# A change to a kernel

A Trainium2 kernel in raw Bass. Each change is traced through the code before it is run; then its result is given, and at the end why.

## The inputs

From the reference program:

~~~python
kernel_name = 'mk_hybrid_d4_jaxref_r8_3d3d64'
~~~

The reference program's inputs, by name, type and shape:

~~~text
L0_attn_a_out: float32 [8, 512, 128]
L0_attn_a_Ww: float32 [128, 128]
L0_attn_a_Wr: float32 [128, 128]
L0_attn_a_decay: float32 [4]
L0_attn_a_log_alpha: float32 [4]
L0_attn_b_norm_w: float32 [128]
L0_attn_b_norm_b: float32 [128]
L0_attn_b_in_w: float32 [512, 128]
L0_attn_b_in_b: float32 [512]
L0_attn_b_conv_w: float32 [256, 1, 4]
L0_attn_b_conv_b: float32 [256]
L0_attn_b_xproj_w: float32 [33, 256]
L0_attn_b_A_log: float32 [16]
L0_attn_b_D: float32 [256]
L0_attn_b_out_w: float32 [128, 256]
L0_attn_b_out_b: float32 [128]
L0_ffn_router_w: float32 [8, 128]
L0_ffn_w1: float32 [8, 128, 512]
L0_ffn_b1: float32 [8, 512]
L0_ffn_w2: float32 [8, 512, 128]
L0_ffn_b2: float32 [8, 128]
L1_attn_a_Wqkv: float32 [384, 128]
L1_attn_a_bqkv: float32 [384]
L1_attn_a_Wo: float32 [128, 128]
L1_attn_a_bo: float32 [128]
L1_attn_b_W_qkv: float32 [384, 128]
L1_attn_b_b_qkv: float32 [384]
L1_attn_b_W_gate: float32 [128, 128]
L1_attn_b_b_gate: float32 [128]
L1_ffn_W1: float32 [8, 128, 512]
L1_ffn_W2: float32 [8, 512, 128]
L1_ffn_Wg: float32 [128, 8]
L1_ffn_bg: float32 [8]
L2_attn_a_w_qkv: float32 [128, 384]
L2_attn_b_norm_w: float32 [128]
L2_attn_b_W_in: float32 [128, 512]
L2_attn_b_conv_w: float32 [256, 1, 4]
L2_attn_b_conv_b: float32 [256]
L2_attn_b_W_x: float32 [256, 33]
L2_attn_b_w_dt: float32 [256]
L2_attn_b_b_dt: float32 [256]
L2_attn_b_A_log: float32 [256, 16]
L2_attn_b_D_param: float32 [256]
L2_attn_b_W_out: float32 [256, 128]
L2_ffn_Wg: float32 [128, 8]
L2_ffn_bg: float32 [8]
L2_ffn_We: float32 [8, 128, 128]
L2_ffn_be: float32 [8, 128]
L3_attn_a_W_kv: float32 [128, 32]
L3_attn_a_g_kv: float32 [32]
L3_attn_a_W_kdec: float32 [32, 128]
L3_attn_a_W_vdec: float32 [32, 128]
L3_attn_a_W_q: float32 [128, 64]
L3_attn_a_W_qdec: float32 [64, 128]
L3_attn_a_W_krope: float32 [128, 512]
L3_attn_a_W_qrope: float32 [64, 512]
L3_attn_a_W_o: float32 [128, 128]
L3_attn_b_W_in: float32 [776, 128]
L3_attn_b_conv_w: float32 [512, 1, 7]
L3_attn_b_conv_b: float32 [512]
L3_attn_b_dt_bias: float32 [4]
L3_attn_b_A_log: float32 [4]
L3_attn_b_Dp: float32 [4]
L3_attn_b_fc_D_w: float32 [4, 256]
L3_attn_b_norm_w: float32 [256]
L3_attn_b_W_out: float32 [128, 256]
L3_ffn_wqkv: float32 [2, 128, 1536]
L3_ffn_q_scale: float32 [2, 64]
L3_ffn_k_scale: float32 [2, 64]
L3_ffn_wo: float32 [2, 512, 128]
L3_ffn_ln_g: float32 [2, 128]
L3_ffn_ln_b: float32 [2, 128]
L3_ffn_w1: float32 [2, 128, 682]
L3_ffn_b1: float32 [2, 682]
L3_ffn_w2: float32 [2, 341, 128]
L3_ffn_b2: float32 [2, 128]
~~~

## The kernel

This version passes the check below. Parts that the changes do not touch are left out, as marked.

~~~python
from contextlib import ExitStack, contextmanager
from itertools import count
import concourse.bass as bass
from concourse import mybir
ALU = mybir.AluOpType
ACT = mybir.ActivationFunctionType
AX = mybir.AxisListType
F32 = mybir.dt.float32
P = 128
START = 1
BATCH = 8
T = 512
TOK = BATCH * T
SERIAL = count(1)
# ... lines 15 to 36 left out
        loaded = ctx.enter_context(nc.semaphore(f"{name}_loaded"))
# ... lines 38 to 47 left out
    def __call__(self, ins, signal=None, value=None):
# ... lines 49 to 60 left out
    tensors = {"square": ([P, TOK], F32), "wb": ([P, 2], F32), "to_row": ([P, BATCH, BATCH], F32), "from_row": ([P, BATCH, P], F32), "inverse": ([P, T], F32)}
    signals = "wb_loaded filled rows_ready mean_ready diff_ready square_ready var_ready std_ready inverse_ready spread out_ready"
    with stage(nc, name, tensors, signals) as (block, t, s):
        ps, square = g["ps"], t["square"]
        loads = [(t["wb"][:, k:k + 1], x) for k, x in enumerate((weight, bias)) if x is not None]
# ... lines 66 to 120 left out
HEADS = 16
HD = 8
KT = T // P
# ... lines 124 to 128 left out
CELL = 6 * HD
def after(b, per, k):
    return b * per + k if k > 0 else b * per
NH = HEADS
GH = NH // 2
def paired_attention(nc, g, w, kind, d):
# ... lines 135 to 137 left out
    HALVES = NH // 2
    ROWS = MAX_ROW + 3
    tensors = {"split": ([P, 3, 2, T], BF16), "rest": ([P, 2, T], F32), "qs": ([P, 2, HALVES, T], BF16), "ks": ([P, 2, HALVES, T], BF16), "negmax": ([P, KT, NH], F32),
               "maxrow": ([GH, 2, T], F32), "maxsplit": ([GH, 2, 3, T], BF16), "vaug": ([P, 2, KT, NH * CELL], F32), "pt": ([P, 2, KT, T], F32), "o": ([P, 2, T], F32),
               "sel": ([P, 4, P], F32), "sums": ([P, T], F32), "w": ([P, 3, P], F32)}
    loads = [("sel", "sel"), ("w", kind + "_w")]
    if l1:
        tensors |= {"bias": ([P, 3], F32), "wo": ([P, P], F32), "bo": ([P, 1], F32), "rows": ([P, 3, T], F32), "vturn": ([P, T], F32), "ctx": ([P, T], F32)}
# ... lines 146 to 194 left out
    signals = ("loaded pool_ready ready4 ready5 ready6 ready7 taken4 taken5 taken6 taken7 hi_ready lo_ready written first_stacked second_stacked rows_written rows_back maxes_split max_written "
               "max_stacked turned_ready exp_ready pv_done o_copied ctx_written ctx_back added pool vec")
    with stage(nc, kind, tensors, signals) as (block, t, s):
        h, x, ps = g["h"], g["x"], g["ps"]
        parts_d, maxes_d, square_d = d["parts"], d["maxes"], d["square"]
        STACKED = 16 * 2 * 2 * COMBOS
        LOADED = 16 * len(loads)
# ... lines 202 to 213 left out
            load(sp, s["loaded"], [((t[a][:, :] if len(tensors[a][0]) == 2 else t[a][:, :, :]), w[b]) for a, b in loads])
# ... lines 215 to 510 left out
def rotary_attention(nc, g, w, d):
# ... lines 512 to 514 left out
    HALVES = NH // 2
    scale = KEYED ** -0.5
    first = lambda kt: kt * P
    tensors = {"qs": ([P, 2, HALVES, T], F32), "ks": ([P, 2, HALVES, T], F32), "negmax": ([P, KT, NH], F32), "maxrow": ([GH, 2, T], F32), "vaug": ([P, 2, KT, NH * CELL], F32),
               "pt": ([P, 2, KT, T], F32), "o": ([P, 2, T], F32), "sel": ([P, 4, P], F32), "sums": ([P, T], F32), "nope": ([P, 2, T], F32), "prod": ([P, 2, 4, T], F32), "rope": ([P, 2, 2, T], F32),
               "wkv": ([P, 32], F32), "gkv": ([32, 1], F32), "wq": ([P, 64], F32), "wkdec": ([32, P], F32), "wqdec": ([64, P], F32), "wvdec": ([32, P], F32), "wkrope": ([P, 4, P], F32),
               "wqrope": ([64, 4, P], F32), "wo": ([P, P], F32), "cos": ([P, T], F32), "sin": ([P, T], F32), "masks": ([P, 2, 3, P], F32), "masksb": ([P, 2, 3, P], BF16),
               "kvc": ([32, 2, T], F32), "kvsq": ([32, T], F32), "qc": ([64, T], F32), "mean32": ([32, P], F32)}
    loads = [("sel", "sel")] + [(a, "L3a_" + a) for a in ("wkv", "gkv", "wq", "wkdec", "wqdec", "wvdec", "wkrope", "wqrope", "wo", "cos", "sin", "masks")]
# ... lines 524 to 576 left out
    signals = ("loaded pool_ready ready6 ready7 taken6 taken7 squared rooted scaled rope_made nope_written rope_written0 rope_written1 first_stacked second_stacked max_written "
               "max_stacked turned_ready exp_ready pv_done o_copied pool vec")
    with stage(nc, "L3a", tensors, signals) as (block, t, s):
        h, x, ps = g["h"], g["x"], g["ps"]
        nope_d, rope_d, row_d = d["nope"], d["rope"], d["row"]
        STACKED = 16 * 2 * 2 * 3
        LOADED = 16 * len(loads)
# ... lines 584 to 595 left out
            load(sp, s["loaded"], [(t[a][tuple(slice(None) for _ in tensors[a][0])], w[b]) for a, b in loads])
# ... lines 597 to 665 left out
                    pool.tensor_tensor(t["rope"][:, k % 2, 0, :], prod[:, 0, :], prod[:, 3, :], ALU.subtract).then_inc(s["rope_made"], 1)
                    pool.tensor_tensor(t["rope"][:, k % 2, 1, :], prod[:, 2, :], prod[:, 1, :], ALU.add).then_inc(s["rope_made"], 1)
# ... lines 668 to 888 left out
SUB = 32
HALF = BATCH // 2
# ... lines 891 to 893 left out
    tensors = {"ww": ([P, P], F32), "wr": ([P, P], F32), "tables": ([P, 12, P], F32), "cols": ([P, 4], F32), "scalars": ([P, 8], F32),
               "rk": ([P, BATCH, T + 1], F32), "v": ([P, BATCH, T], F32), "square": ([P, 2, T], F32), "o": ([P, BATCH, T], F32), "lmask": ([P, 6, P], F32), "tick": ([P, 5], F32),
               "K": pair, "R": pair, "RG": pair, "VT": pair, "KG": pair, "T": pair, "Tt": pair, "M": ([P, 2, 4, HALF, P], F32), "I": pair, "KTg": pair, "P1": pair,
               "VR": pair, "VN": pair, "S": pair, "nS": pair, "nU": pair, "Z": pair, "Y": pair}
# ... lines 898 to 900 left out
        h, x, ps = g["h"], g["x"], g["ps"]
# ... lines 902 to 907 left out
        LOADED = 16 * 4
# ... lines 909 to 951 left out
                    def each(q, bank, lhsT, rhs, start=True, stop=True, transpose=False):
                        for j in range(HALF):
                            out = ps[:, 4 * q + bank, j * P:(j + 1) * P]
                            a = t[lhsT][:, q, j, :] if isinstance(lhsT, str) else lhsT(j)
                            if transpose:
                                mm = pe.transpose(out, a, g["ident"][:, :])
                            else:
                                mm = pe.matmul(out, a, t[rhs][:, q, j, :] if isinstance(rhs, str) else rhs, start=start, stop=stop)
                        return mm
# ... lines 961 to 1062 left out
                own(vec.tensor_scalar(t["square"][:, 1, :], t["square"][:, 1, :], 1e-12, None, ALU.max))
# ... lines 1064 to 1085 left out
                                own(vec.tensor_tensor(t["T"][:, q, :, :], t["T"][:, q, :, :], full(q, 1), ALU.subtract))
# ... lines 1087 to 1118 left out
    tensors = {"in_w": ([P, 4 * P], F32), "in_b": ([P, 4], F32), "conv_w": ([P, 2, 4], F32), "conv_b": ([P, 2], F32),
               "c_w": ([P, 2, 16], F32), "D": ([P, 2], F32), "out_w": ([P, 2, P], F32), "out_b": ([P, 1], F32),
               "sixteenth": ([16, P], F32), "padded": ([P, 2, T + 3], F32), "silu_z": ([P, 2, T], F32), "conv": ([P, 2, T], F32),
               "xc": ([P, 2, T], F32), "c": ([16, T], F32), "gate": ([P, T], F32), "y": ([P, 2, T], F32), "res": ([P, T], F32)}
    with stage(nc, "l0b", tensors, "loaded pads_set sixteenth_set in_ready xi_ready z_ready conv_done xc_ready c_ready c_copied mean_ready gate_ready y_ready out_ready res_ready vec done") as (block, t, s):
        h, xn, x, ps = g["h"], g["xn"], g["x"], g["ps"]
# ... lines 1125 to 1129 left out
        LOADED = 16 * 8
# ... lines 1131 to 1203 left out
    tensors = {"w": ([P, 4 * P], F32), "bias": ([P, 4], F32), "q": ([P, 2, T], F32), "k": ([P, 2, T], F32), "v": ([P, 2, T], F32),
               "gate": ([P, 2, T], F32), "kv": ([P, T], F32), "sum": ([P, T], F32), "qg": ([P, T], F32), "one": ([P, T], F32)}
# ... lines 1206 to 1245 left out
PAIRS = LOCAL_HEADS // 2
# ... lines 1247 to 1567 left out
FF_TILES = 3
# ... lines 1569 to 1580 left out
def gated_feed_forward(nc, g, w, layer):
    tensors = {"w1": ([P, 6, P], F32), "b1": ([P, 6], F32), "w2": ([P, 3, P], F32), "b2": ([P, 1], F32), "gelu": ([P, 2, FF_TILES, T], F32)}
# ... lines 1583 to 1623 left out
def selective_scan(nc, g, w):
# ... lines 1625 to 1627 left out
    tensors = {"in_w": ([P, 4 * P], F32), "conv_w": ([P, 2, 4], F32), "conv_b": ([P, 2], F32), "x_w": ([P, 2, P], F32), "w_dt": ([P, 2], F32), "b_dt": ([P, 2], F32),
# ... lines 1629 to 1633 left out
    with stage(nc, "l2b", tensors, names) as (block, t, s):
        h, xn, x, ps = g["h"], g["xn"], g["x"], g["ps"]
        loads = [("in_w", 2), ("conv_w", 3), ("conv_b", 2), ("x_w", 3), ("w_dt", 2), ("b_dt", 2), ("A", 3), ("D", 2), ("out_w", 3), ("pick", 3)]
        LOADED = 16 * len(loads)
# ... lines 1638 to 1721 left out
        def _(vec):
# ... lines 1723 to 1726 left out
            with vec.Fori(0, BATCH) as b:
                own = Chain(vec, s["vec"], b, 22, 1)
                for k in range(2):
                    vec.wait_ge(s["in_taken"], START + b * 4 + k + 1)
                    for tap in range(4):
# ... lines 1732 to 1734 left out
                        else:
                            ins = vec.scalar_tensor_tensor(out=t["conv"][:, k, :], in0=taken, scalar=t["conv_w"][:, k, tap:tap + 1], in1=t["conv"][:, k, :],
# ... lines 1737 to 1742 left out
                rest, parts = t["rest"], t["parts"]
# ... lines 1744 to 1778 left out
EXPERTS = 8
TILES = TOK // P
HIDDEN = 512
HT = HIDDEN // P
CAPACITY = -(-3 * TOK // (2 * EXPERTS))
BLOCK = 256
BLOCKS = EXPERTS * CAPACITY // BLOCK
# ... lines 1786 to 1791 stand in the diff
    grid = [P, TILES, EXPERTS]
    flat = [P, TILES]
    tensors = {"w": ([P, EXPERTS], F32), "bias": (grid, F32), "logits": (grid, F32), "order": (grid, F32), "hot": (grid, F32), "hot2": (grid, F32), "a": (grid, F32),
               "top": (flat, F32), "top2": (flat, F32), "rank": (flat, F32), "sum": (flat, F32), "share": (grid, F32),
               "parts": ([P, TILES, 3, EXPERTS], BF16), "identb": ([P, P], BF16)}
    with stage(nc, name, tensors, "loaded route_cleared logits_ready vec exp_wanted exp_ready shares_ready turned") as (block, t, s):
# ... lines 1798 to 1803 left out
        def _(pool):
            for half in route:
                pool.memset(half[:, :], 0.0).then_inc(s["route_cleared"], 1)
            pool.tensor_copy(t["identb"][:, :], g["ident"][:, :]).then_inc(s["route_cleared"], 1)
        @block.tensor
        def _(pe):
# ... lines 1810 to 1812 left out
            mm.then_inc(s["logits_ready"], 1)
            pe.wait_ge(s["shares_ready"], START + 1)
            pe.wait_ge(s["route_cleared"], START + len(route) + 1)
            for n in range(TILES):
                mm = pe.matmul(ps[0:3 * EXPERTS, n // 4, (n % 4) * P:(n % 4 + 1) * P], t["parts"][:, n, :, :].rearrange("p k e -> p (k e)"), t["identb"][:, :], start=True, stop=True)
                if n % 4 == 3:
                    mm.then_inc(s["turned"], 1)
        @block.scalar
        def _(act):
            act.wait_ge(s["exp_wanted"], START + 1)
            act.activation(t["a"][:, :, :], t["a"][:, :, :], ACT.Exp).then_inc(s["exp_ready"], 1)
            act.wait_ge(s["route_cleared"], START + len(route) + 1)
            for n in range(BATCH):
                act.wait_ge(s["turned"], START + n + 1)
# ... lines 1827 to 1829 left out
        def _(vec):
# ... lines 1831 to 1838 left out
            vec.wait_ge(s["logits_ready"], START + 1)
# ... lines 1840 to 1845 left out
            vec.wait_ge(s["exp_ready"], START + 1)
# ... lines 1847 to 1852 left out
            share, parts = t["share"][:, :, :], t["parts"]
# ... lines 1854 to 1857 left out
def expert_weights(nc, w, name, biases):
    shapes = {"up": [P, EXPERTS, HIDDEN], "down": [P, EXPERTS, HIDDEN]}
    pairs = [("up", w[name + "_w1"]), ("down", w[name + "_w2"])]
# ... lines 1861 to 1864 left out
def sent_experts(nc, g, w, weights, kind, func):
    capacity = kind == "L0"
    name = kind + "e"
    grid, flat, major = [P, TILES, EXPERTS], [P, TILES], [P, EXPERTS, TILES]
# ... lines 1869 to 1889 stand in the diff
        ahead, loaded, LOADED = weights
        t = ahead | own
        LOADED_HERE = 16 * len(loads)
# ... lines 1893 to 1909 stand in the diff
            pool.memset(t["upto"][:, :], 1.0).then_inc(s["made"], 1)
            pool.memset(t["run"][:, :, :], 1.0).then_inc(s["made"], 1)
# ... lines 1912 to 1938 stand in the diff
                if k >= 5:
                    pe.wait_ge(s["rows_ready"], START + k - 4)
                for i in range(4):
                    n = 4 * k + i
                    mm = pe.transpose(ps[:, 3 + k % 5, half(i)], h[:, n * P:(n + 1) * P], g["ident"][:, :])
                mm.then_inc(s["rows_turned"], 1)
            pe.wait_ge(s["loaded"], START + LOADED_HERE)
            for n in range(TILES):
                mm = pe.matmul(ps[:, 0, n * EXPERTS:(n + 1) * EXPERTS], h[:, n * P:(n + 1) * P], t["wr"][:, :], start=True, stop=True)
            mm.then_inc(s["logits_ready"], 1)
            for k in range(2):
                turn_rows(k)
            pe.wait_ge(s["pool_ready"], START + 2)
            pe.wait_ge(s["hot_ready"], START + 1)
            hot = t["hot"][:, :, :].rearrange("p n e -> p (n e)")
            pe.matmul(ps[:, 1, 0:TILES * EXPERTS], t["upto"][:, :], hot, start=True, stop=True)
            pe.matmul(ps[:, 2, 0:TILES * EXPERTS], t["all"][:, :], hot, start=True, stop=True).then_inc(s["counts_ready"], 1)
            for k in range(2, 8):
                turn_rows(k)
            pe.wait_ge(loaded, LOADED)
            def weight(j, k, f):
                if capacity:
                    return t[("up", "down")[k]][:, j * BLOCK // CAPACITY, f * P:(f + 1) * P]
                return t["taken"][:, j % STAGED, k, f * P:(f + 1) * P]
            def turn_in(j):
                pe.wait_ge(s[f"slots{j // PER}"], START + 16)
# ... lines 1965 to 1971 stand in the diff
                    pe.wait_ge(s["weights_taken"], START + 2 * j + 1)
                pe.wait_ge(s["turned_ready"], START + j + 1)
                if j >= 2:
                    pe.wait_ge(s["act_ready"], START + 2 * (j - 1))
                for f in range(HT):
                    mm = pe.matmul(ps[:, 2 + 2 * (j % 2) + f // 2, f % 2 * BLOCK:(f % 2 + 1) * BLOCK], weight(j, 0, f), t["turned"][:, j % 2, :], start=True, stop=True)
                    if f % 2:
                        mm.then_inc(s["up_ready"], 1)
            def down(j):
                if not capacity:
                    pe.wait_ge(s["weights_taken"], START + 2 * j + 2)
                pe.wait_ge(s["act_ready"], START + 2 * j + 2)
                if j:
                    pe.wait_ge(s["eo_ready"], START + j)
                for f in range(HT):
                    mm = pe.matmul(ps[:, 6, 0:BLOCK], weight(j, 1, f), t["act"][:, j % 2, f, :], start=(f == 0), stop=(f == HT - 1))
                mm.then_inc(s["down_done"], 1)
            def turn_out(j):
                pe.wait_ge(s["eo_ready"], START + j + 1)
                if j:
                    pe.wait_ge(s["back_ready"], START + j)
                for i in range(2):
                    mm = pe.transpose(ps[:, 7, half(i)], t["eo"][:, j % 2, half(i)], g["ident"][:, :])
                mm.then_inc(s["out_turned"], 1)
            turn_in(0)
            turn_in(1)
            for j in range(BLOCKS + 2):
# ... lines 1999 to 2002 left out
                if 1 <= j <= BLOCKS:
                    down(j - 1)
                if j + 2 < BLOCKS:
                    turn_in(j + 2)
            for k in range(BATCH):
# ... lines 2008 to 2029 stand in the diff
                for k in range(2):
                    act.wait_ge(s["up_ready"], START + 2 * j + k + 1)
                    bank = 2 + 2 * (j % 2) + k
                    if capacity:
                        e = j * BLOCK // CAPACITY
                        act.activation(t["act"][:, j % 2, 2 * k, :], ps[:, bank, 0:BLOCK], func, bias=t["b1"][:, e, 2 * k:2 * k + 1])
# ... lines 2036 to 2041 stand in the diff
            counts = lambda bank: ps[:, bank, 0:TILES * EXPERTS].rearrange("p (n e) -> p n e", e=EXPERTS)
            by_expert = lambda bank: ps[:, bank, 0:TILES * EXPERTS].rearrange("p (n e) -> p e n", e=EXPERTS)
            line = lambda a: t[a][:, :, :].rearrange("p e n -> p (e n)")
            vec.wait_ge(s["loaded"], START + LOADED_HERE)
            vec.wait_ge(s["logits_ready"], START + 1)
# ... lines 2047 to 2052 left out
            if capacity:
                own(vec.tensor_tensor(t["a"][:, :, :], t["logits"][:, :, :], wide(t["top"]), ALU.subtract), s["exp_wanted"], 1)
                vec.wait_ge(s["exp_ready"], START + 1)
                own(vec.tensor_reduce(t["sum"][:, :], t["a"][:, :, :], AX.X, ALU.add))
                own(vec.reciprocal(t["sum"][:, :], t["sum"][:, :]))
            vec.wait_ge(s["pool_ready"], START + 2)
# ... lines 2059 to 2064 stand in the diff
                own(vec.tensor_tensor_scan(t["upper"][:, :], t["all"][:, 0:EXPERTS], t["used"][:, :], 0.0, ALU.mult, ALU.add))
                own(vec.tensor_tensor(t["start"][:, :], t["upper"][:, :], t["used"][:, :], ALU.subtract))
                own(vec.tensor_scalar(t["start"][:, :], t["start"][:, :], float(BLOCK), -1.0, ALU.mult, ALU.add))
            own(vec.tensor_tensor(t["prefix"][:, :, :], t["prefix"][:, :, :], t["total"][:, :, :], ALU.subtract))
            own(vec.tensor_tensor(t["place"][:, :, :], t["prefix"][:, :, :].rearrange("p e n -> p n e"), counts(1), ALU.add))
# ... lines 2070 to 2074 left out
                starts = t["start"][:, :].rearrange("p (o e) -> p o e", o=1).broadcast_to(grid)
                own(vec.tensor_tensor(t["place"][:, :, :], t["place"][:, :, :], starts, ALU.add))
            own(vec.tensor_tensor(t["place"][:, :, :], t["place"][:, :, :], t["hot"][:, :, :], ALU.mult))
            own(vec.tensor_reduce(t["slot"][:, :], t["place"][:, :, :], AX.X, ALU.add))
            if capacity:
# ... lines 2080 to 2086 stand in the diff
                own(vec.tensor_copy(t["to"][:, :], t["slot"][:, :]), s["to_ready"], 1)
                uppers = t["upper"][:, :].rearrange("p (o e) -> p o e", o=1).broadcast_to([P, BLOCKS, EXPERTS])
# ... lines 2089 to 2096 stand in the diff
                vec.tensor_copy(t["turned"][:, j % 2, :], ps[:, j % 2, 0:BLOCK]).then_inc(s["turned_ready"], 1)
            take_in(0)
            take_in(1)
            for j in range(BLOCKS + 2):
                if j >= 2:
                    vec.wait_ge(s["out_turned"], START + j - 1)
                    vec.tensor_copy(t["back"][:, j - 2, :], ps[:, 7, 0:BLOCK]).then_inc(s["back_ready"], 1)
                if 1 <= j <= BLOCKS:
                    vec.wait_ge(s["down_done"], START + j)
                    if j >= 3:
                        vec.wait_ge(s["out_turned"], START + j - 2)
                    if capacity:
                        e = (j - 1) * BLOCK // CAPACITY
                        vec.tensor_scalar(t["eo"][:, (j - 1) % 2, :], ps[:, 6, 0:BLOCK], t["b2"][:, e:e + 1], None, ALU.add).then_inc(s["eo_ready"], 1)
                    else:
                        vec.tensor_copy(t["eo"][:, (j - 1) % 2, :], ps[:, 6, 0:BLOCK]).then_inc(s["eo_ready"], 1)
# ... lines 2113 to 2122 stand in the diff
            for k in range(BATCH):
                if capacity and k + 1 < BATCH:
                    weigh(k + 1)
                vec.wait_ge(s["end_turned"], START + k + 1)
                vec.tensor_tensor(x[:, batch_cols(k)], x[:, batch_cols(k)], ps[:, k, :], ALU.add)
def linear_weights(nc, w, name):
    return loaded_ahead(nc, name, {"w": [P, EXPERTS, P], "b": [P, P], "pick": [P, EXPERTS, P]}, [("w", w[name + "_w"]), ("b", w[name + "_b"]), ("pick", w["pick"])])
def linear_experts(nc, g, weights, name, route):
    with stage(nc, name, {"weighted": ([P, 2, T], F32), "pickb": ([P, EXPERTS, P], BF16)}, "pick_ready route_ready weighted used out_ready added") as (block, own, s):
        h, x, ps = g["h"], g["x"], g["ps"]
        ahead, loaded, LOADED = weights
        t = ahead | own
        @block.gpsimd
        def _(pool):
            pool.wait_ge(loaded, LOADED)
            pool.tensor_copy(t["pickb"][:, :, :], t["pick"][:, :, :]).then_inc(s["pick_ready"], 1)
        @block.tensor
        def _(pe):
            pe.wait_ge(loaded, LOADED)
            pe.wait_ge(s["pick_ready"], START + 1)
            with pe.Fori(0, BATCH) as b:
                pe.wait_ge(s["added"], START + b)
                pe.matmul(ps[:, 4, :], t["b"][:, :], route[1][:, batch_cols(b)], start=True, stop=False)
                for e in range(EXPERTS + 1):
                    if e < EXPERTS:
                        pe.wait_ge(s["weighted"], START + (b * EXPERTS + e - 1 if e else b * EXPERTS))
                        pe.matmul(ps[:, e % 2, :], t["pickb"][:, e, :], route[0][:, batch_cols(b)], start=True, stop=True).then_inc(s["route_ready"], 1)
                    if e:
                        pe.wait_ge(s["weighted"], START + b * EXPERTS + e)
# ... lines 2152 to 2154 left out
        def _(vec):
            with vec.Fori(0, BATCH) as b:
                for e in range(EXPERTS):
                    vec.wait_ge(s["route_ready"], START + b * EXPERTS + e + 1)
                    vec.wait_ge(s["used"], START + (b * 7 + e - 1 if e >= 2 else b * 7))
                    vec.tensor_tensor(t["weighted"][:, e % 2, :], h[:, batch_cols(b)], ps[:, e % 2, :], ALU.mult).then_inc(s["weighted"], 1)
                vec.wait_ge(s["out_ready"], START + b + 1)
                vec.tensor_tensor(x[:, batch_cols(b)], x[:, batch_cols(b)], ps[:, 4, :], ALU.add).then_inc(s["added"], 1)
def two_way_scan(nc, g, w):
    full = ([P, 4, T], F32)
    tensors = {"in_w": ([P, 7, P], F32), "conv_w": ([P, 4, 7], F32), "conv_b": ([P, 4], F32), "dt_b": ([P, 1], F32), "A": ([P, 1], F32), "back": ([P, 1], F32),
# ... lines 2166 to 2171 left out
    with stage(nc, "l3b", tensors, names) as (block, t, s):
        h, x, ps = g["h"], g["x"], g["ps"]
        loads = [("in_w", 3), ("conv_w", 3), ("conv_b", 2), ("dt_b", 2), ("A", 2), ("back", 2), ("D", 2), ("fc", 4), ("norm_w", 2), ("out_w", 3), ("pick", 3), ("masked", 3)]
        LOADED = 16 * len(loads)
# ... lines 2176 to 2246 left out
        def _(act):
# ... lines 2248 to 2250 left out
            with act.Fori(0, BATCH) as b:
                own = Chain(act, s["act"], b, 2)
                act.wait_ge(s["added"], START + b)
                for e in range(7):
                    act.wait_ge(s["in_ready"], START + b * 7 + e + 1)
                    bank = ps[:, 6 + e % 2, :]
                    if e < 4:
                        ins = act.activation(t["padded"][:, e, 3:3 + T], bank, ACT.Copy)
                    elif e < 6:
                        ins = act.activation(t["silu_z"][:, e - 4, :], bank, ACT.Silu)
                    else:
                        ins = act.activation(t["u"][:, :], bank, ACT.Identity, bias=t["dt_b"][:, 0:1])
# ... lines 2263 to 2275 left out
                for i in range(8):
# ... lines 2277 to 2279 left out
                    for st in tiles(d):
                        lo, hi = beyond(d, st)
                        sign, bias = (1.0, t["ncols"][:, st, i:i + 1]) if d == 0 else (-1.0, t["cols"][:, st, i:i + 1])
# ... lines 2283 to 2292 left out
        def _(vec):
# ... lines 2294 to 2297 left out
            with vec.Fori(0, BATCH) as b:
                own = Chain(vec, s["vec"], b, 44, 1)
                for k in range(4):
                    vec.wait_ge(s["in_taken"], START + b * 7 + k + 1)
                    for tap in range(7):
# ... lines 2303 to 2305 left out
                        else:
                            ins = vec.scalar_tensor_tensor(out=t["conv"][:, k, :], in0=taken, scalar=t["conv_w"][:, k, tap:tap + 1], in1=t["conv"][:, k, :],
# ... lines 2308 to 2325 left out
                vec.wait_ge(s["rows_turned"], START + b + 1)
                turned = ps[:, 6, :].rearrange("p (st c) -> p st c", st=4)[:, :, 0:8]
# ... lines 2328 to 2336 left out
                for k in range(2):
# ... lines 2338 to 2341 left out
                    ins = vec.tensor_tensor(t["y"][:, k, 0:T - 1], t["y"][:, k, 0:T - 1], ps[:, 6 + k, 1:T], ALU.add)
# ... lines 2343 to 2346 left out
                    y = t["y"][:, k, :]
                    own(vec.scalar_tensor_tensor(out=y, in0=y, scalar=t["norm_w"][:, k:k + 1], in1=t["sq"][:, 0, :], op0=ALU.mult, op1=ALU.mult))
                    own(vec.tensor_tensor(y, y, t["silu_z"][:, k, :], ALU.mult), s["y_ready"], b * 2 + k + 1)
                vec.wait_ge(s["out_ready"], START + b + 1)
# ... lines 2351 to 2357 stand in the diff
    with ExitStack() as ctx:
# ... lines 2359 to 2374 stand in the diff
                pool.memset(g["blank"][:, :], 0.0).then_inc(s["blank_ready"], 1)
                pool.memset(g["mean_mat"][:, :], 1.0 / P)
                pool.memset(g["eps"][:, 0:1], 1e-5)
                pool.memset(g["eps"][:, 1:2], 1e-6)
                pool.memset(g["ident"][:, :], 1.0).then_inc(s["zeroed"], 1)
# ... lines 2380 to 2393 left out
def stage_l0b(nc, g, w):
    norm(nc, g, w)
    with nc.sbuf_tensor(f"xn{next(SERIAL)}", [P, TOK], F32) as xn:
# ... lines 2397 to 2407 left out
def stage_l2f(nc, g, w):
    with linear_weights(nc, w, "L2e") as weights:
        norm(nc, g, w)
        with nc.sbuf_tensor(f"route{next(SERIAL)}", [P, TOK], BF16) as route_parts, nc.sbuf_tensor(f"route{next(SERIAL)}", [P, TOK], F32) as route_rows:
# ... lines 2412 to 2426 left out
def stage_l2b(nc, g, w):
    norm(nc, g, w)
    with nc.sbuf_tensor(f"xn{next(SERIAL)}", [P, TOK], F32) as xn:
# ... lines 2430 to 2435 left out
def stage_l3f(nc, g, w):
    norm(nc, g, w)
    for layer in range(2):
        local_attention(nc, g, w, layer)
        with nc.sbuf_tensor(f"xn{next(SERIAL)}", [P, TOK], F32) as xn:
# ... lines 2441 to 2447 left out
def layout(inp):
# ... lines 2449 to 2467 left out
    for name, w1, w2 in (("L0e", inp["L0_ffn_w1"], inp["L0_ffn_w2"]), ("L1e", inp["L1_ffn_W1"], inp["L1_ffn_W2"])):
        o[name + "_w1"] = w1.transpose(1, 0, 2)
        o[name + "_w2"] = w2.reshape(EXPERTS, HT, P, P).transpose(2, 0, 1, 3).reshape(P, EXPERTS, HIDDEN)
    o["L0e_b1"] = inp["L0_ffn_b1"].reshape(EXPERTS, HT, P).transpose(2, 0, 1)
    rows = lambda a: np.concatenate([a, a, a, np.zeros((P - 3 * EXPERTS, P), np.float32)])
# ... lines 2473 to 2478 stand in the diff
    o["L2e_b"] = rows(inp["L2_ffn_be"])
    wqkv = inp["L2_attn_a_w_qkv"]
    o["L2a_w"] = wqkv.reshape(P, 3, P)
    part = inp["L1_attn_a_Wqkv"].reshape(16, 3, HD, P)
# ... lines 2483 to 2497 left out
    for n in range(HEADS):
        for i in range(HD):
            row = 32 * (n % 4) + 16 * (n // 4 % 2) + i
# ... lines 2501 to 2521 left out
    row = np.arange(P)[:, None]
# ... lines 2523 to 2528 left out
    order = np.concatenate([np.arange(2 * P), 2 * P + np.concatenate([np.arange(64), 128 + np.arange(64), 64 + np.arange(64), 192 + np.arange(64)])])
# ... lines 2530 to 2575 left out
def kernel(**inputs):
# ... lines 2577 to 2581 left out
    for name, a in layout({k: np.asarray(v) for k, v in inputs.items()}).items():
        arrays[f"in_{name}_dram"] = a
        weights[name] = nc.dram_tensor(f"in_{name}_dram", a.shape, mybir.dt.from_np(a.dtype), kind="ExternalInput").ap()
# ... lines 2585 to 2588 left out
~~~

## The check

Each version is built for the chip and then run in the instruction-level simulator with its race detector on. The run must end, and the outputs must be finite and agree with the reference within bounds. A version can fail by a data race, a semaphore race, a deadlock, NaN or inf, wrong values, a read of memory that it has not written, or a refusal by the build. The simulator fills memory that was never written with NaN and refuses most reads of bytes that still belong to an earlier tile. The race detector takes semaphore waits and drains, with what follows from them, as order. Queue order serves between TensorE's matmuls and transposes, except in the row-tile case below; on another engine it does not order a compute instruction's write after an earlier compute instruction's read, whatever the distance. It also counts as data races, when nothing orders them, two engines on one PSUM bank and 32-partition quadrant, reads included; two matmuls from different row tiles of one tiling mode into one bank and quadrant; and two Pool instructions in which different Q7 cores both read or both write the same 16 partitions, the cores being counted from each operand's start partition. A wait on an engine's compute instruction covers its earlier compute instructions. Most reads of SBUF or PSUM bytes last written under another tensor's name are refused, padding included.

## Change 1, to the kernel above

~~~diff
--- before.py
+++ after.py
@@ -1786,6 +1786,8 @@
 SLOTS = BLOCK * BLOCKS
 LOADS = 8
 STAGED = 3
+ROW = P + 4
+BLANK_SENT = 16 * (BLOCKS + TOK // BLOCK)
 INT32 = mybir.dt.int32
 assert SLOTS >= TOK + EXPERTS * (BLOCK - 1) - BLOCK + 1 and CAPACITY % BLOCK == 0
 def router(nc, g, w, name, route):
@@ -1869,21 +1871,23 @@
     tensors = {"wr": ([P, EXPERTS], F32), "bias": (grid, F32), "order": (grid, F32), "logits": (grid, F32), "hot": (grid, F32), "place": (grid, F32), "a": (grid, F32),
                "top": (flat, F32), "rank": (flat, F32), "slot": (flat, F32), "to": (flat, INT32), "total": (major, F32), "prefix": (major, F32), "run": (major, F32),
                "upto": ([P, P], F32), "all": ([P, P], F32),
-               "rows": ([P, TILES, P], F32), "slots": ([P, BLOCKS, 2 * P], F32), "turned": ([P, 2, BLOCK], F32), "act": ([P, 2, HT, BLOCK], F32), "eo": ([P, 2, BLOCK], F32),
-               "back": ([P, BLOCKS, 2 * P], F32)}
-    loads = [("wr", kind + "r_w"), ("bias", kind + "r_bias"), ("order", "order")]
+               "rows": ([P, TILES, ROW], F32), "slots": ([P, BLOCKS, 2, ROW], F32), "done": ([P, TILES, P], F32), "turned": ([P, 2, BLOCK], F32), "act": ([P, 2, HT, BLOCK], F32), "eo": ([P, 2, BLOCK], F32),
+               "back": ([P, BLOCKS, 2 * P], F32), "token": (flat, F32), "count": ([P, EXPERTS], F32), "filled": ([P, 2 * BLOCKS], F32), "spare": ([P, 2 * BLOCKS], F32),
+               "goal": ([P, 2 * BLOCKS], F32), "home": ([P, 2 * BLOCKS], INT32)}
+    loads = [("wr", kind + "r_w"), ("bias", kind + "r_bias"), ("order", "order"), ("token", "token"), ("spare", "spare")]
     if capacity:
-        tensors |= {"starts": (grid, F32), "trash": (flat, F32), "dropped": (flat, F32), "from": (flat, INT32), "sum": (flat, F32)}
-        loads += [("starts", "L0e_starts"), ("trash", "L0e_trash")]
+        tensors |= {"starts": (grid, F32), "trash": (flat, F32), "dropped": (flat, F32), "sum": (flat, F32), "within": ([P, 2 * BLOCKS], F32)}
+        loads += [("starts", "L0e_starts"), ("trash", "L0e_trash"), ("within", "L0e_within")]
     else:
         tensors |= {"steps": ([P, EXPERTS, TOK // BLOCK], F32), "blocks": ([P, BLOCKS, EXPERTS], F32), "used": ([P, EXPERTS], F32), "start": ([P, EXPERTS], F32),
-                    "upper": ([P, EXPERTS], F32), "owner": ([P, BLOCKS], F32), "expert": ([P, BLOCKS], INT32), "taken": ([P, STAGED, 2, HIDDEN], F32)}
-        loads += [("steps", "L1e_steps"), ("blocks", "L1e_blocks")]
-    signals = ("loaded made pool_ready logits_ready vec hot_ready exp_wanted exp_ready counts_ready rows_turned rows_ready to_ready from_ready owners_ready in_turned turned_ready up_ready "
-               "act_ready down_done eo_ready out_turned back_ready stored weighted end_turned weights_taken " + " ".join(f"slots{k}" for k in range(LOADS)))
+                    "upper": ([P, EXPERTS], F32), "owner": ([P, BLOCKS], F32), "expert": ([P, BLOCKS], INT32), "taken": ([P, STAGED, 2, HIDDEN], F32),
+                    "slot_id": ([P, 2 * BLOCKS, EXPERTS], F32), "above": ([P, 2 * BLOCKS, EXPERTS], F32), "end": ([P, EXPERTS], F32)}
+        loads += [("steps", "L1e_steps"), ("blocks", "L1e_blocks"), ("slot_id", "L1e_slots")]
+    signals = ("loaded made pool_ready logits_ready vec hot_ready exp_wanted exp_ready counts_ready rows_turned rows_ready tokens_ready to_ready owners_ready homes_ready in_turned turned_ready up_ready "
+               "act_ready down_done eo_ready out_turned back_ready weighted end_turned weights_taken " + " ".join(f"slots{k}" for k in range(LOADS)) + " " + " ".join(f"done{k}" for k in range(BATCH)))
     use = g["uses"]
     g["uses"] += 1
-    SENT, FETCHED = 16 * TILES * (use + 1), 64 * (use + 1)
+    SENT, RETURNED = 16 * TILES * (use + 1), 16 * 2 * BLOCKS * (use + 1)
     with stage(nc, name, tensors, signals) as (block, own, s):
         h, x, ps = g["h"], g["x"], g["ps"]
         sent_d, done_d = w["scratch"]["sent"], w["scratch"]["done"]
@@ -1893,17 +1897,16 @@
         PER = BLOCKS // LOADS
         wide = lambda a: a[:, :].rearrange("p (n o) -> p n o", o=1).broadcast_to(grid)
         whole = lambda a: a[tuple([slice(None)] * len(a.shape))]
-        fetch_by = t["from"] if capacity else t["to"]
         half = lambda k: slice(k * P, (k + 1) * P)
         @block.sync
         def _(sp):
             load(sp, s["loaded"], [(whole(t[a]), w[b]) for a, b in loads])
             sp.wait_ge(g["sent"], SENT)
             for k in range(LOADS):
-                sp.dma_start(t["slots"][:, k * PER:(k + 1) * PER, :], sent_d[k * PER * BLOCK:(k + 1) * PER * BLOCK].rearrange("(n p k) d -> p n (k d)", p=P, k=2)).then_inc(s[f"slots{k}"], 16)
-            for j in range(BLOCKS):
-                sp.wait_ge(s["back_ready"], START + j + 1)
-                sp.dma_start(done_d[j * BLOCK:(j + 1) * BLOCK].rearrange("(p k) d -> p (k d)", p=P), t["back"][:, j, :]).then_inc(s["stored"], 16)
+                sp.dma_start(t["slots"][:, k * PER:(k + 1) * PER, :, :].rearrange("p n k d -> p n (k d)"), sent_d[k * PER * BLOCK:(k + 1) * PER * BLOCK].rearrange("(n p k) d -> p n (k d)", p=P, k=2)).then_inc(s[f"slots{k}"], 16)
+            sp.wait_ge(g["returned"], RETURNED)
+            for k in range(BATCH):
+                sp.dma_start(t["done"][:, 4 * k:4 * k + 4, :], done_d[k * T:(k + 1) * T].rearrange("(n p) d -> p n d", p=P)).then_inc(s[f"done{k}"], 16)
         @block.gpsimd
         def _(pool):
             pool.memset(t["all"][:, :], 1.0).then_inc(s["made"], 1)
@@ -1912,27 +1915,21 @@
             pool.wait_ge(s["made"], START + 3)
             pool.memset(t["run"][:, :, 0:1], 0.0).then_inc(s["pool_ready"], 1)
             pool.affine_select(out=t["upto"][:, :], in_=t["upto"][:, :], compare_op=ALU.is_ge, fill=0.0, base=0, pattern=[[1, P]], channel_multiplier=-1).then_inc(s["pool_ready"], 1)
-            pool.wait_ge(g["slots_blank"], 16 * (SLOTS // T))
+            pool.wait_ge(s["loaded"], START + LOADED_HERE)
+            pool.tensor_copy(t["rows"][:, :, P:ROW], t["token"][:, :].rearrange("p (n o) -> p n o", o=1).broadcast_to([P, TILES, ROW - P])).then_inc(s["tokens_ready"], 1)
+            pool.wait_ge(s["tokens_ready"], START + 1)
+            pool.wait_ge(g["blank_sent"], BLANK_SENT)
             pool.wait_ge(s["to_ready"], START + 1)
             for n in range(TILES):
                 if n % 4 == 0:
                     pool.wait_ge(s["rows_ready"], START + n // 4 + 1)
                 pool.indirect_dma_start(out=sent_d, out_offset=bass.IndirectOffsetOnAxis(ap=t["to"][:, n:n + 1], axis=0), in_=t["rows"][:, n, :], in_offset=None).then_inc(g["sent"], 16)
-            if capacity:
-                pool.wait_ge(s["from_ready"], START + 1)
-            else:
-                pool.wait_ge(loaded, LOADED)
-                pool.wait_ge(s["owners_ready"], START + 1)
-                for j in range(BLOCKS):
-                    owner = pool.value_load(t["expert"][0:1, j:j + 1], min_val=0, max_val=EXPERTS - 1)
-                    if j >= STAGED:
-                        pool.wait_ge(s["down_done"], START + j - STAGED + 1)
-                    for k, a in enumerate(("up", "down")):
-                        pool.tensor_copy(t["taken"][:, j % STAGED, k, :], t[a][:, :, :].rearrange("p e d -> p (e d)")[:, bass.ds(owner * HIDDEN, HIDDEN)]).then_inc(s["weights_taken"], 1)
-            pool.wait_ge(g["sent"], SENT)
-            pool.wait_ge(s["stored"], START + 16 * BLOCKS)
-            for n in range(TILES):
-                pool.indirect_dma_start(out=t["rows"][:, n, :], out_offset=None, in_=done_d, in_offset=bass.IndirectOffsetOnAxis(ap=fetch_by[:, n:n + 1], axis=0)).then_inc(g[f"fetched{n // 4}"], 16)
+            for j in range(BLOCKS):
+                if j % PER == 0:
+                    pool.wait_ge(s["homes_ready"], START + j // PER + 1)
+                pool.wait_ge(s["back_ready"], START + j + 1)
+                for i in range(2):
+                    pool.indirect_dma_start(out=done_d, out_offset=bass.IndirectOffsetOnAxis(ap=t["home"][:, 2 * j + i:2 * j + i + 1], axis=0), in_=t["back"][:, j, half(i)], in_offset=None).then_inc(g["returned"], 16)
         @block.tensor
         def _(pe):
             def turn_rows(k):
@@ -1965,7 +1962,7 @@
                 if j >= 2:
                     pe.wait_ge(s["turned_ready"], START + j - 1)
                 for i in range(2):
-                    mm = pe.transpose(ps[:, j % 2, half(i)], t["slots"][:, j, half(i)], g["ident"][:, :])
+                    mm = pe.transpose(ps[:, j % 2, half(i)], t["slots"][:, j, i, 0:P], g["ident"][:, :])
                 mm.then_inc(s["in_turned"], 1)
             def up(j):
                 if not capacity:
@@ -2008,22 +2005,32 @@
                 if capacity:
                     pe.wait_ge(s["weighted"], START + k + 1)
                 else:
-                    pe.wait_ge(g[f"fetched{k}"], FETCHED)
+                    pe.wait_ge(s[f"done{k}"], START + 16)
                 for i in range(4):
-                    mm = pe.transpose(ps[:, k, half(i)], t["rows"][:, 4 * k + i, :], g["ident"][:, :])
+                    mm = pe.transpose(ps[:, k, half(i)], t["done"][:, 4 * k + i, :], g["ident"][:, :])
                 mm.then_inc(s["end_turned"], 1)
         @block.scalar
         def _(act):
             for k in range(2):
                 act.wait_ge(s["rows_turned"], START + k + 1)
-                act.activation(t["rows"][:, 4 * k:4 * k + 4, :].rearrange("p n d -> p (n d)"), ps[:, 3 + k % 5, :], ACT.Copy).then_inc(s["rows_ready"], 1)
+                act.activation(t["rows"][:, 4 * k:4 * k + 4, 0:P], ps[:, 3 + k % 5, :].rearrange("p (n d) -> p n d", d=P), ACT.Copy).then_inc(s["rows_ready"], 1)
             if capacity:
                 act.wait_ge(s["exp_wanted"], START + 1)
                 act.activation(t["a"][:, :, :], t["a"][:, :, :], ACT.Exp).then_inc(s["exp_ready"], 1)
             for k in range(2, 8):
                 act.wait_ge(s["rows_turned"], START + k + 1)
-                act.activation(t["rows"][:, 4 * k:4 * k + 4, :].rearrange("p n d -> p (n d)"), ps[:, 3 + k % 5, :], ACT.Copy).then_inc(s["rows_ready"], 1)
+                act.activation(t["rows"][:, 4 * k:4 * k + 4, 0:P], ps[:, 3 + k % 5, :].rearrange("p (n d) -> p n d", d=P), ACT.Copy).then_inc(s["rows_ready"], 1)
             act.wait_ge(loaded, LOADED)
+            def take_weights(j):
+                owner = act.value_load(t["expert"][0:1, j:j + 1], min_val=0, max_val=EXPERTS - 1)
+                if j >= STAGED:
+                    act.wait_ge(s["down_done"], START + j - STAGED + 1)
+                for k, a in enumerate(("up", "down")):
+                    act.activation(t["taken"][:, j % STAGED, k, :], t[a][:, :, :].rearrange("p e d -> p (e d)")[:, bass.ds(owner * HIDDEN, HIDDEN)], ACT.Copy).then_inc(s["weights_taken"], 1)
+            if not capacity:
+                act.wait_ge(s["owners_ready"], START + 1)
+                for j in range(STAGED - 1):
+                    take_weights(j)
             for j in range(BLOCKS):
                 if j >= 2:
                     act.wait_ge(s["down_done"], START + j - 1)
@@ -2036,6 +2043,8 @@
                         act.activation(t["act"][:, j % 2, 2 * k + 1, :], ps[:, bank, BLOCK:2 * BLOCK], func, bias=t["b1"][:, e, 2 * k + 1:2 * k + 2]).then_inc(s["act_ready"], 1)
                     else:
                         act.activation(t["act"][:, j % 2, 2 * k:2 * k + 2, :].rearrange("p f n -> p (f n)"), ps[:, bank, :], func).then_inc(s["act_ready"], 1)
+                if not capacity and j + STAGED - 1 < BLOCKS:
+                    take_weights(j + STAGED - 1)
         @block.vector
         def _(vec):
             own = Chain(vec, s["vec"])
@@ -2059,6 +2068,7 @@
             vec.wait_ge(s["counts_ready"], START + 1)
             own(vec.tensor_copy(t["total"][:, :, :], by_expert(2)))
             own(vec.tensor_tensor_scan(line("prefix"), line("run"), line("total"), 0.0, ALU.mult, ALU.add))
+            own(vec.tensor_copy(t["count"][:, :], t["prefix"][:, :, TILES - 1]))
             if not capacity:
                 own(vec.tensor_tensor(t["steps"][:, :, :], t["prefix"][:, :, TILES - 1:TILES].broadcast_to([P, EXPERTS, TOK // BLOCK]), t["steps"][:, :, :], ALU.is_gt))
                 own(vec.tensor_reduce(t["used"][:, :], t["steps"][:, :, :], AX.X, ALU.add))
@@ -2080,7 +2090,6 @@
                 own(vec.tensor_tensor(t["trash"][:, :], t["trash"][:, :], t["slot"][:, :], ALU.subtract))
                 own(vec.tensor_tensor(t["trash"][:, :], t["trash"][:, :], t["dropped"][:, :], ALU.mult))
                 own(vec.tensor_tensor(t["to"][:, :], t["trash"][:, :], t["slot"][:, :], ALU.add), s["to_ready"], 1)
-                vec.tensor_copy(t["from"][:, :], t["slot"][:, :]).then_inc(s["from_ready"], 1)
                 own(vec.tensor_scalar(t["dropped"][:, :], t["dropped"][:, :], -1.0, 1.0, ALU.mult, ALU.add))
                 own(vec.tensor_tensor(t["sum"][:, :], t["sum"][:, :], t["dropped"][:, :], ALU.mult))
             else:
@@ -2089,8 +2098,29 @@
                 own(vec.tensor_tensor(t["blocks"][:, :, :], t["blocks"][:, :, :], uppers, ALU.is_ge))
                 own(vec.tensor_reduce(t["owner"][:, :], t["blocks"][:, :, :], AX.X, ALU.add))
                 own(vec.tensor_scalar(t["expert"][:, :], t["owner"][:, :], float(EXPERTS - 1), None, ALU.min), s["owners_ready"], 1)
+            if capacity:
+                counted = t["count"][:, :].rearrange("p (e o) -> p e o", o=1).broadcast_to([P, EXPERTS, 2 * BLOCKS // EXPERTS])
+                six = lambda a: t[a][:, :].rearrange("p (e o) -> p e o", e=EXPERTS)
+                own(vec.tensor_tensor(six("filled"), counted, six("within"), ALU.is_gt))
+            else:
+                each = lambda a: t[a][:, :].rearrange("p (o e) -> p o e", o=1).broadcast_to([P, 2 * BLOCKS, EXPERTS])
+                own(vec.tensor_tensor(t["end"][:, :], t["start"][:, :], t["count"][:, :], ALU.add))
+                own(vec.tensor_tensor(t["above"][:, :, :], t["slot_id"][:, :, :], each("start"), ALU.is_gt))
+                own(vec.tensor_tensor(t["slot_id"][:, :, :], t["slot_id"][:, :, :], each("end"), ALU.is_le))
+                own(vec.tensor_tensor(t["above"][:, :, :], t["above"][:, :, :], t["slot_id"][:, :, :], ALU.mult))
+                own(vec.tensor_reduce(t["filled"][:, :], t["above"][:, :, :], AX.X, ALU.add))
             vec.wait_ge(loaded, LOADED)
+            def find_homes(k):
+                vec.wait_ge(s[f"slots{k}"], START + 16)
+                cols = slice(2 * PER * k, 2 * PER * (k + 1))
+                tokens = t["slots"][:, PER * k:PER * (k + 1), :, P]
+                pairs = lambda a: t[a][:, cols].rearrange("p (n k) -> p n k", k=2)
+                own(vec.tensor_tensor(pairs("goal"), tokens, pairs("spare"), ALU.subtract))
+                own(vec.tensor_tensor(t["goal"][:, cols], t["goal"][:, cols], t["filled"][:, cols], ALU.mult))
+                own(vec.tensor_tensor(t["home"][:, cols], t["goal"][:, cols], t["spare"][:, cols], ALU.add), s["homes_ready"], k + 1)
             def take_in(j):
+                if j % PER == 0:
+                    find_homes(j // PER)
                 vec.wait_ge(s["in_turned"], START + j + 1)
                 if j >= 2:
                     vec.wait_ge(s["up_ready"], START + 2 * (j - 1))
@@ -2113,10 +2143,10 @@
                 if j + 2 < BLOCKS:
                     take_in(j + 2)
             def weigh(k):
-                vec.wait_ge(g[f"fetched{k}"], FETCHED)
+                vec.wait_ge(s[f"done{k}"], START + 16)
                 for i in range(4):
                     n = 4 * k + i
-                    ins = vec.tensor_scalar(t["rows"][:, n, :], t["rows"][:, n, :], t["sum"][:, n:n + 1], None, ALU.mult)
+                    ins = vec.tensor_scalar(t["done"][:, n, :], t["done"][:, n, :], t["sum"][:, n:n + 1], None, ALU.mult)
                 ins.then_inc(s["weighted"], 1)
             if capacity:
                 weigh(0)
@@ -2351,7 +2381,7 @@
                 own(vec.tensor_tensor(x[:, batch_cols(b)], x[:, batch_cols(b)], ps[:, 3, :], ALU.add), s["added"], b + 1)
                 own.end()
 def scratch(nc):
-    shapes = {"parts": ([2, 3, P, T], BF16), "maxes": ([HEADS, 3, T], BF16), "square": ([4, P, T], F32), "rope": ([2, 2, 2, P, T], F32), "nope": ([2, P, T], F32), "row": ([HEADS, T], F32), "sent": ([SLOTS + TOK, P], F32), "done": ([SLOTS, P], F32)}
+    shapes = {"parts": ([2, 3, P, T], BF16), "maxes": ([HEADS, 3, T], BF16), "square": ([4, P, T], F32), "rope": ([2, 2, 2, P, T], F32), "nope": ([2, P, T], F32), "row": ([HEADS, T], F32), "sent": ([SLOTS + TOK, ROW], F32), "done": ([TOK + SLOTS, P], F32)}
     return {k: nc.dram_tensor("scratch_" + k, shape, dt, kind="Internal").ap() for k, (shape, dt) in shapes.items()}
 def program(nc, w, out, stages):
     w = w | {"scratch": scratch(nc)}
@@ -2359,16 +2389,18 @@
         g = {"x": ctx.enter_context(nc.sbuf_tensor("x_res", [P, TOK], F32)), "h": ctx.enter_context(nc.sbuf_tensor("h", [P, TOK], F32)),
              "mean_mat": ctx.enter_context(nc.sbuf_tensor("mean_mat", [P, P], F32)), "eps": ctx.enter_context(nc.sbuf_tensor("eps", [P, 2], F32)),
              "ident": ctx.enter_context(nc.sbuf_tensor("ident", [P, P], F32)),
-             "blank": ctx.enter_context(nc.sbuf_tensor("blank", [P, T], F32)), "slots_blank": ctx.enter_context(nc.semaphore("slots_blank")),
+             "blank": ctx.enter_context(nc.sbuf_tensor("blank", [P, 2 * ROW], F32)), "blank_sent": ctx.enter_context(nc.semaphore("blank_sent")),
              "ps": ctx.enter_context(nc.psum_tensor("ps", [P, 8, T], F32)), "uses": 0}
-        g |= {k: ctx.enter_context(nc.semaphore(k)) for k in ["sent"] + [f"fetched{k}" for k in range(BATCH)]}
+        g |= {k: ctx.enter_context(nc.semaphore(k)) for k in ("sent", "returned")}
         with stage(nc, "begin", {}, "x_loaded blank_ready zeroed") as (block, t, s):
             @block.sync
             def _(sp):
                 x_loaded = load(sp, s["x_loaded"], [(g["x"][:, :], w["x"])])
                 sp.wait_ge(s["blank_ready"], START + 1)
-                for k in range(SLOTS // T):
-                    sp.dma_start(w["scratch"]["sent"][k * T:(k + 1) * T].rearrange("(p k) d -> p (k d)", p=P), g["blank"][:, :]).then_inc(g["slots_blank"], 16)
+                for k in range(BLOCKS):
+                    sp.dma_start(w["scratch"]["sent"][k * BLOCK:(k + 1) * BLOCK].rearrange("(p k) d -> p (k d)", p=P), g["blank"][:, :]).then_inc(g["blank_sent"], 16)
+                for k in range(TOK // BLOCK):
+                    sp.dma_start(w["scratch"]["done"][k * BLOCK:(k + 1) * BLOCK].rearrange("(p k) d -> p (k d)", p=P), g["blank"][:, 0:2 * P]).then_inc(g["blank_sent"], 16)
                 sp.wait_ge(s["x_loaded"], START + x_loaded)
             @block.gpsimd
             def _(pool):
@@ -2473,6 +2505,11 @@
     o["L0e_b2"] = inp["L0_ffn_b2"].T
     o["L0e_starts"] = np.broadcast_to((CAPACITY * np.arange(EXPERTS) - 1).astype(np.float32), (P, TILES, EXPERTS))
     o["L0e_trash"] = (SLOTS + np.arange(P)[:, None] + P * np.arange(TILES)[None, :]).astype(np.float32)
+    slot = np.arange(BLOCKS)[None, :, None] * BLOCK + np.arange(P)[:, None, None] * 2 + np.arange(2)
+    o["token"] = (np.arange(P)[:, None] + P * np.arange(TILES)[None, :]).astype(np.float32)
+    o["spare"] = (TOK + slot).reshape(P, 2 * BLOCKS).astype(np.float32)
+    o["L0e_within"] = (slot % CAPACITY).reshape(P, 2 * BLOCKS).astype(np.float32)
+    o["L1e_slots"] = np.broadcast_to(slot.reshape(P, 2 * BLOCKS, 1).astype(np.float32), (P, 2 * BLOCKS, EXPERTS))
     o["L1e_steps"] = np.broadcast_to(BLOCK * np.arange(TOK // BLOCK, dtype=np.float32), (P, EXPERTS, TOK // BLOCK))
     o["L1e_blocks"] = np.broadcast_to(np.arange(BLOCKS, dtype=np.float32)[:, None], (P, BLOCKS, EXPERTS))
     o["L2e_w"] = inp["L2_ffn_We"].transpose(2, 0, 1)
~~~

### Trace

1. Inventory.
- Constants: `ROW`=132, `BLANK_SENT`=16*(24+16)=640. BLOCKS=24, SLOTS=6144, PER=3, TILES=32, CAPACITY=768.
- Tensors: `rows` and `slots` gain 4 columns per row. New are `done`, `token`, `count`, `filled`, `spare`, `goal`, `home`; `within` for L0; `slot_id`, `above`, `end` for L1. `from` goes.
- Semaphores: `tokens_ready`, `homes_ready`, `done0..7`, and global `returned` and `blank_sent`. `from_ready`, `stored`, `fetched*` and `slots_blank` go.
- SP: no stores any more; it loads `done` after `returned`.
- Pool: fills the token columns, scatters `back` to `done_d` by `home`; the weight copies leave it.
- PE: reads `slots[:, j, i, 0:P]` and `done`.
- ACT: strided `rows` write; `take_weights`.
- Vector: `count`, `filled`, `find_homes`; `weigh` works on `done`.
- Scratch, blanking and layout tables.

2. Shapes of the blanking. `blank` is [128, 264]. One `sent` block is 256 rows of 132, seen as [128, 264], so 24 blocks cover 6144 rows. One `done` block is [128, 256], read from `blank[:, 0:2 * P]`, and 16 blocks cover 4096 token rows. That is 40 DMAs of 16, or 640, equal to `BLANK_SENT`. The memset covers all of `blank`, and SP waits `blank_ready`.

3. Are the scatters ordered after the blanks? `pool.wait_ge(g["blank_sent"], BLANK_SENT)` stands before the first indirect DMA, and the `done_d` scatters follow it on Pool. The wait is for the full total.

4. Token columns. Pool writes `rows[:, :, 128:132]` from `token` broadcast to [128, 32, 4]; ACT writes `rows[:, 4k:4k+4, 0:128]`. The bytes are disjoint and together make all 132 columns. Pool first waits `loaded` at START+LOADED_HERE, and the count follows `len(loads)`. The sending DMA waits `tokens_ready` and, every fourth tile, `rows_ready`. So no unwritten column is sent. The ACT source is [128, 4, 128] and matches its output.

5. Do slot, column and token agree? `slots` loads "(n p k) d", so partition p, block n, half k holds slot 256n+2p+k. The transpose of half i puts it at column `half(i)`, row p, and `turn_out` brings it back to `back[p, j, half(i)]`. `home[p, 2j+i]` comes from `slots[p, j, i, P]`, the same slot. The host's `slot` array is n*256 + 2p + k, reshaped to column 2n+k. `token` is p+128n, the order in which `rows` tile n was transposed, and the `done` load "(n p) d" at offset 512k puts token 128(4k+n)+p in tile 4k+n. All agree.

6. Filled slots, L0. The scan resets where `run` is 0 at n=0, so `prefix[:, e, 31]` is the expert's total; `count` is copied before `prefix` has `total` subtracted. Column c belongs to block c//2, expert c//6, and `six` splits 48 into 8 by 6. `count > slot % 768` marks ranks below min(count, 768). Dropped tokens go to rows from 6144 on, outside the slots.

7. Filled slots, L1. `start` is 256*s-1. `slot > start` and `slot <= start + count` selects exactly count slots. The experts' ranges do not overlap, so the sum is 0 or 1. Each step goes through `own`; the body of `Chain.__call__` is left out, but its use is the one seen elsewhere, with `homes_ready` valued k+1.

8. Could stale tokens in the second use send rows astray? Unfilled slots keep an old token number, or 0 in the first use. `goal = (token - spare) * filled`, then `+ spare`, gives spare = 4096+slot exactly. All values stay under 10240, exact in fp32. Spares and tokens are distinct, so no index repeats within or across DMAs, and 10239 fits in `[TOK + SLOTS, P]`.

9. Token rows never returned: dropped L0 tokens read the blanked zeros or, in the second use, the first use's finite rows, times `sum` 0. In L1 each token has a filled slot, so each row is rewritten. Finite in both.

10. Pool's scatter loop. j=0 waits `homes_ready` 1 and `back_ready` 1; j=3 waits `homes_ready` 2; j=23 waits 8 and 24. Vector runs `find_homes(0)` in `take_in(0)`, `find_homes(1)` in `take_in(3)`, reached at loop trip 1, and `find_homes(7)` in `take_in(21)` at trip 19. Each comes before the matching back copy at trip j+2. Vector waits only `slots{k}` there, which SP issues without needing Pool's loop. No cycle.

11. Removed waits. Pool's `sent` wait guarded overwriting `rows`; the fetch now lands in `done`, and nothing rewrites `rows`. SP still waits SENT. `stored` is replaced by `returned`: 48 DMAs of 16 = 768 per use, RETURNED = 768*(use+1). SP then loads eight pieces, each on its own semaphore, and that wait also covers the reads of `back`.

12. End transposes write banks 0 to 7 after `done{k}`, directly in L1 or through `weighted` in L0. Behind `done{k}` stand `returned`, all 24 `back_ready`, hence Vector's reads of banks 7, 6, 0 and 1; behind `down_done` stand ACT's reads of banks 2 to 5. A bank conflict is ruled out. `weigh` writes `done` in place, PE waits `weighted`, and the adds wait `end_turned`.

13. Do ACT's weight copies deadlock? `take_weights(0)` and `(1)` run before the loop, after `owners_ready`, which Vector signals without needing ACT's loop. Trip j does activations for j, then `take_weights(j+2)`, waiting `down_done` ≥ j when j+2≥3. At j=1 that needs down(0): it needs `act_ready` 2 and `weights_taken` 2, both given. At j=10 down(9) needs activations of block 9 and copy 9, done at trips 9 and 7. Last copy, 23, is at j=21. up(j) needs `weights_taken` 2j+1, given at trip j-2. PE lines 1999 to 2002 are left out, but down(j-1) needs nothing from ACT later than trip j-1.

14. Reuse of `taken[j%3]`: the copy for block 3 waits `down_done` 1, set by the last matmul of down(0), which covers up(0)'s reads. RAW is covered by the two `weights_taken` waits. ACT reads `up`/`down` after `loaded`; columns reach 7*512+512=4096, the width. `value_load` moves from Pool to ACT with the same arguments. The Trainium skill says nothing of that builder call on ACT; an SBUF-to-SBUF Copy is ordinary ACT work.

15. Space, L1, bytes per partition: x and h 32768, global constants 2080, rows 16896, slots 25344, done 16384, back 24576, turned+act+eo 12288, weights 32768, taken 12288, slot_id+above 3072, the rest about 14000. About 192000, well under about 212,800.

16. Forecast. No fault was found. The riskiest new access is the scatter into `done_d` by `home` and its readback; `sp.wait_ge(g["returned"], RETURNED)` closes the readback, and the mask with `spare` keeps the indices unique and in range. What remains open is whether the builder accepts `act.value_load` with a register-held slice.

Verdict before the run: it passes the check (chance of passing: 83 in 100).

### Result

The version passed the check. It also gave the right result on a Trainium2 chip.

## Why change 1 passed

A near version read memory that it had not written, or went out of bounds:

~~~text
RuntimeError: Attempt to read data for sbuf tensor s6_L0e_rows (id: 71) accessed memory that's potentially conflicting with
  - s5_norm_square (line 21, 
~~~

From that version to this one:

~~~diff
--- before.py
+++ after.py
@@ -1917,5 +1917,5 @@
             pool.affine_select(out=t["upto"][:, :], in_=t["upto"][:, :], compare_op=ALU.is_ge, fill=0.0, base=0, pattern=[[1, P]], channel_multiplier=-1).then_inc(s["pool_ready"], 1)
             pool.wait_ge(s["loaded"], START + LOADED_HERE)
-            pool.tensor_copy(t["rows"][:, :, P:P + 1], t["token"][:, :].rearrange("p (n o) -> p n o", o=1)).then_inc(s["tokens_ready"], 1)
+            pool.tensor_copy(t["rows"][:, :, P:ROW], t["token"][:, :].rearrange("p (n o) -> p n o", o=1).broadcast_to([P, TILES, ROW - P])).then_inc(s["tokens_ready"], 1)
             pool.wait_ge(s["tokens_ready"], START + 1)
             pool.wait_ge(g["blank_sent"], BLANK_SENT)
~~~

The easiest place to break is the padding of `rows`. `ROW = P + 4` makes a row 132 columns, and `in_=t["rows"][:, n, :]` sends all of them. ACT fills only columns 0 to 127, through `t["rows"][:, 4 * k:4 * k + 4, 0:P]`. Columns 128 to 131 depend on one Pool line: `pool.tensor_copy(t["rows"][:, :, P:ROW], ... .broadcast_to([P, TILES, ROW - P]))`. `pool.wait_ge(s["tokens_ready"], START + 1)` and the `rows_ready` waits put both writes before the scatters.

The near version wrote `P:P + 1`, so columns 129, 130 and 131 were never written under the name `rows`. The bytes there last belonged to another tensor. Its message names `s6_L0e_rows` as the tensor read and `s5_norm_square` as the conflicting owner. The reader is not printed; it is likely the first indirect DMA of L0.

The deciding rule is the stated check: most reads of SBUF or PSUM bytes last written under another tensor's name are refused, padding included. The message agrees. Only column `P` carries the token number into `find_homes`, and the transposes take `0:P`, so the other three columns feed no printed computation. The near version on a chip: not run.

The trace in hindsight. The forecast was right. Step 4 decided it: columns 0 to 127 from ACT plus 128 to 131 from Pool make all 132, "So no unwritten column is sent."

Step 10 is false in "j=23 waits 8 and 24": `if j % PER == 0` puts the `homes_ready` 8 wait at j=21, and j=23 waits only `back_ready` 24. Step 15 is false in "global constants 2080": 512 + 512 + 1056 + 8 for `eps` is 2088. Step 5 is false in "at column `half(i)`, row p": the transpose turns row p of `slots` into column `i * P + p` of the bank, spread over the partitions. None of these changes a conclusion.

Step 7 relied on the left-out body of `Chain.__call__` by its use elsewhere, and step 13 worked around left-out PE lines. The build settles the doubt over `act.value_load` with a register-held slice, and the chip run gave the right result with it.

To carry over. When a change pads a tensor's rows and a DMA sends the whole row, check that every padding column is written under that tensor's name before the DMA, even where later code uses only one of them.
